# A change to a kernel

A Trainium2 kernel in raw Bass. Each change is traced through the code before it is run; then its result is given, and at the end why.

## The inputs

From the reference program:

~~~python
kernel_name = 'mk_gnn_resnorm_d2_gnn_r8_f32ec6'
~~~

The reference program's inputs, by name, type and shape:

~~~text
x: float32 [6250, 256]
src: int32 [106250]
dst: int32 [106250]
edge_weight1: float32 [106250, 1]
L0_gnn_mW1: float32 [513, 256]
L0_gnn_mb1: float32 [256]
L0_gnn_ln_g: float32 [256]
L0_gnn_ln_b: float32 [256]
L0_gnn_mW2: float32 [256, 256]
L0_gnn_mb2: float32 [256]
L0_gnn_uW1: float32 [512, 256]
L0_gnn_ub1: float32 [256]
L0_gnn_uW2: float32 [256, 256]
L0_gnn_ub2: float32 [256]
L1_gnn_W: float32 [256, 256]
L1_gnn_b: float32 [256]
~~~

## The kernel

This version passes the check below. Parts that the changes do not touch are left out, as marked.

~~~python
import concourse.bass as bass
from concourse import mybir
from contextlib import ExitStack
N = 6250
D = 256
E = 106250
P = 128
H = D // P
LN_EPS = 1e-5
QT = 4
TILES = -(-E // P)
CHUNKS = -(-TILES // P)
FULL = E // P
REST = E - FULL * P
NB = 125
BLOCKS = N // NB
QUADS = -(-(TILES + BLOCKS - 1) // QT)
VISITS = QUADS * QT
ROWS = N + NB
PAD = N
PARTS = 3
CW = D + 1
MW = 264
BUCKETS = BLOCKS + 1
PART_QUADS = (108, QUADS - 108)
PART_ROWS = tuple(n * QT * P for n in PART_QUADS)
CROWS = 2 * P
CTILES = tuple(n // CROWS for n in PART_ROWS)
CVISITS = (270, 275)
CFROM = (0, 270)
CALL = 545
CSLOTS = 5
HCHUNK = 8
HCHUNKS = tuple(n * QT // HCHUNK for n in PART_QUADS)
assert all(t + BLOCKS - 1 <= v for t, v in zip(CTILES, CVISITS)) and HCHUNKS == (54, 56)
ROUND = 1.5 * 2.0 ** 23
MAGIC = 0x5F3759DF
XSLOTS = 4
NEWTON = 3
NEWTON_OPS = 3 + 3 * NEWTON
TILE_QUADS = -(-TILES // QT)
RING = 64
RING_QUADS = RING // QT
BEHIND = BLOCKS - 1
assert RING - BEHIND < 4 * QT
assert BLOCKS * NB == N and REST > 0 and NB + PARTS == P and D == 256
def gnn(nc, x, src, dst, edge_w, mW1, mb1, ln_g, ln_b, mW2, mb2, uW1, ub1, uW2, ub2, W, b, out):
    f32, i32, bf16 = mybir.dt.float32, mybir.dt.int32, mybir.dt.bfloat16
    ALU = mybir.AluOpType
    ACT = mybir.ActivationFunctionType
    AX = mybir.AxisListType
    p_tab = nc.dram_tensor("p_tab", (ROWS, D), f32, kind="Internal").ap()
    rec_tab = nc.dram_tensor("rec_tab", (CHUNKS * P * P, 3), f32, kind="Internal").ap()
    x1_tab = nc.dram_tensor("x1_tab", (ROWS, D), f32, kind="Internal").ap()
    loc_tab = nc.dram_tensor("loc_tab", (1, VISITS * P), bf16, kind="Internal").ap()
    wgt_tab = nc.dram_tensor("wgt_tab", (1, VISITS * P), f32, kind="Internal").ap()
    msg_tab = [nc.dram_tensor(f"msg_tab{i}", (PART_ROWS[i], MW), f32, kind="Internal").ap() for i in range(2)]
    with ExitStack() as ctx:
        def sb(name, shape, dt=f32):
            return ctx.enter_context(nc.sbuf_tensor(name, shape, dt))
        def sem(name):
            return ctx.enter_context(nc.semaphore(name))
# ... lines 63 to 69 left out
        onesf = sb("onesf", [P, P])
        nodes = sb("nodes", [P, NB], bf16)
        w2 = sb("w2", [P, H, D])
        u1 = sb("u1", [P, 2 * H, D])
# ... lines 74 to 80 left out
        ROWS_W = BLOCKS * CW
        BIG_W = BLOCKS * D
        WORK_W = 14800
# ... lines 84 to 95 left out
        vblk, vslot, cblk, crow0 = (vtab[32 * i:32 * i + 1, :] for i in range(4))
        cboff = sb("cboff", [P, CALL])
        esrc = sb("esrc", [P, CHUNKS * P], i32)
        bstb = sb("bstb", [NB, BLOCKS, 6])
# ... lines 100 to 104 left out
        def region(start, size):
            at_[0], at_[1] = start, start + size
        def cut(shape, dt=f32, parts=P):
            n = 1
            for m in shape:
                n *= m
            words = n if dt != bf16 else -(-n // 2)
            ap = arena[:, at_[0]:at_[0] + words]
            at_[0] += words
            assert at_[0] <= at_[1], at_
            ap = ap if dt == f32 else ap.bitcast(dt)[:, 0:n]
            names = "abcd"[:len(shape)]
            ap = ap.rearrange(f"p ({' '.join(names)}) -> p {' '.join(names)}", **dict(zip(names, shape)))
            return ap[0:parts]
# ... lines 119 to 127 left out
        crows_at = at_[0]
        crow = cut([CSLOTS, 2, MW])
        chot = cut([2, 2, NB])
        region(0, ROWS_W)
        loaded = cut([3, CHUNKS, P])
# ... lines 133 to 137 left out
        VCH = -(-VISITS // P)
# ... lines 139 to 148 left out
        cnum = cut([3, max(CVISITS)])
        region(crows_at, CSLOTS * 2 * MW + 2 * 2 * NB)
        w1 = cut([2 * H, D])
        wl = cut([H, D])
# ... lines 153 to 168 left out
        hist = sb("hist", [P, 2, BUCKETS])
        cum = sb("cum", [P, 2, 2, BUCKETS])
        start = sb("start", [P, 2, BUCKETS])
        ccmp = sb("ccmp", [P, 2, BLOCKS])
        clast = sb("clast", [P, 2, 2])
        ctop = sb("ctop", [P, 2, 2])
        bst = sb("bst", [P, 2, QT, 6])
        mom = sb("mom", [P, 2, 5, QT])
        nwt = sb("nwt", [P, 2, 4, QT])
# ... lines 178 to 187 left out
        W_ALL = CHUNKS * P
# ... lines 189 to 196 left out
        ps = ctx.enter_context(nc.psum_tensor("ps", [P, 8, 512], f32))
        PM, PZ, PP, PK, PC = 0, 2, 4, 6, 7
        xrows = big
        def flat(ap):
            return ap.rearrange("p a b -> p (a b)")
        SPLIT = ((0, 112), (112, NB))
        GROUP = 10
        STORES = 32 * (BLOCKS // GROUP)
        NORM_ORDER = (("dve", GROUP, 0), ("act", GROUP, 2), ("dve", 2 * GROUP, 1), ("pool", GROUP, 4), ("act", 2 * GROUP, 3))
        def by_place(rows_, group):
            return rows_[group * GROUP * NB:(group + 1) * GROUP * NB, :].rearrange("(j p) d -> p j d", p=NB)
# ... lines 208 to 216 left out
        s_hoh, s_hist, s_cum, s_base, s_cpick, s_ctile, s_ctab = (
            sem("s_hoh"), sem("s_hist"), sem("s_cum"), sem("s_base"), sem("s_cpick"), sem("s_ctile"), sem("s_ctab"))
        s_cload = [sem(f"s_cload{i}") for i in range(CSLOTS)]
        s_chot, s_cagg, s_cacc, s_clear, s_msgpad = (sem("s_chot"), sem("s_cagg"), sem("s_cacc"), sem("s_clear"),
                                                     sem("s_msgpad"))
        s_pst = [sem("s_pst0"), sem("s_pst1")]
# ... lines 223 to 231 left out
        EDGE = [["staged", "gat0", "gat1", "loc0", "loc1", "wgt0", "wgt1", "hott", "qexp", "pre", "silu", "bst", "mom", "newt",
# ... lines 233 to 235 left out
        BLOCK = [["cols", "colev", "hmm", "hpre", "hid", "hcols", "hcolev", "omm", "oadd", "res", "stat", "mom", "newt", "norm"],
# ... lines 237 to 241 left out
        def steps(eng, n, lag, step, ahead=0, by=2, slots=2):
            lo = max(4, (lag + 3) // by * by)
            hi = (n - ahead) // by * by
            for q in range(-ahead, lo):
                step(q, q % slots)
            with eng.Fori(lo // by, hi // by) as it:
                for k_ in range(by):
                    step(it * by + k_, k_ % slots)
            for q in range(hi, n + lag):
                step(q, q % slots)
        SHARE = ((0, 3), (3, 5), (5, 8), (8, 10))
        SWITCH = PART_QUADS[0]
        def message_loop(eng, step):
            def shared(k_, first, nth):
                return [(first + j, j, nth + j // CSLOTS) for j in range(*SHARE[k_])]
            for q in range(-2, 4):
                step(q, q % 2, [])
# ... lines 259 to 266 left out
            for q in range(QUADS - 4, QUADS + 4):
                step(q, q % 2, shared(q % 4, 260, 260 // CSLOTS) if q < QUADS else [])
        def last_visits(eng, visits):
            first, nth, whole = CFROM[1], CFROM[1] // CSLOTS, CVISITS[1] // 10
            visits([(first + j, j, nth + j // CSLOTS) for j in range(10)])
            with eng.Fori(1, whole) as it:
                visits([(it * 10 + (first + j), j, it * 2 + (nth + j // CSLOTS)) for j in range(10)])
            visits([(v, v, v // CSLOTS) for v in range(first + whole * 10, CALL)])
        def live(q, n):
            return not isinstance(q, int) or 0 <= q < n
        def half_count(q):
            return q // 2 + 1
        def later(q, n):
            return not isinstance(q, int) or q >= n
# ... lines 281 to 300 left out
        def visit_blocks(eng, q, regs):
            eng.load(regs, vblk[:, bass.ds(q * QT, QT)])
            return [eng.snap(reg, min_val=0, max_val=BLOCKS - 1) for reg in regs]
        def tiles_down(eng):
            eng.wait_ge(s_flag, 1)
            return eng.value_load(down_i[0:1, 0:1], min_val=0, max_val=TILES)
        @block.sync
        def _(sp):
# ... lines 309 to 320 left out
            for dest, row in ((b1b[:, :], mb1), (b2f[:, 0, :], mb2),
                              (ub1b[:, :], ub1), (ub2b[:, :], ub2), (blb[:, :], b)):
                row = row if len(row.shape) == 2 else row.rearrange("(a n) -> a n", a=1)
                sp.dma_start(dest, row.to_broadcast([P, D])).then_inc(s_weights, 16)
            for a, row in enumerate((ln_g, ln_b)):
                for h in range(H):
# ... lines 327 to 335 left out
            def pq_step(q, k):
                n = q + XSLOTS - 1
                if live(n, BLOCKS):
                    if later(n, XSLOTS):
                        sp.wait_ge(s_xt, q)
                    for a, z in SPLIT:
                        sp.dma_start(pxin[a:z, (k - 1) % XSLOTS, :], x[bass.ds(n * NB + a, z - a), :])\
                            .then_inc(s_xload[(k - 1) % XSLOTS], 16)
                if live(q - 1, BLOCKS):
                    o = (k - 1) % 2
                    sp.wait_ge(s_prow, q)
                    for a, z in SPLIT:
                        sp.dma_start(p_tab[bass.ds((q - 1) * NB + a, z - a), :], prow[a:z, o, :])\
                            .then_inc(s_pst[o], 16)
            steps(sp, BLOCKS, 1, pq_step, ahead=XSLOTS - 1, by=XSLOTS, slots=XSLOTS)
            sp.wait_ge(s_wsplit, 2)
            sp.dma_start(big[NB:NB + 1, :, :], mW1[2 * D:2 * D + 1, :].unsqueeze(1).to_broadcast([1, BLOCKS, D]))\
                .then_inc(s_wrow, 16)
            whole = VISITS // P
# ... lines 355 to 360 left out
            def place_rows(q, par):
                if later(q, 2):
                    sp.wait_ge(e[0]["qexp"], q - 1)
                sp.dma_start(lrow[0:NB, par, :], loc_tab[:, bass.ds(q * (QT * P), QT * P)].to_broadcast([NB, QT * P]))\
                    .then_inc(e[0][f"loc{par}"], 16)
                sp.dma_start(hott[NB:NB + 1, par, :, :].rearrange("p u n -> p (u n)"),
                             wgt_tab[:, bass.ds(q * (QT * P), QT * P)]).then_inc(e[0][f"wgt{par}"], 16)
            def step_0(q, par, group):
                if live(q + 2, QUADS):
                    place_rows(q + 2, par)
                visits(group)
            load_reg = sp.alloc_register("sp_crow")
            def load_messages(v, slot, part):
                if later(v, CSLOTS):
                    sp.wait_ge(s_cagg, v - CSLOTS + 1)
                sp.load([load_reg], crow0[:, bass.ds(v, 1)])
                first = sp.snap(load_reg, min_val=0, max_val=PART_ROWS[part] - CROWS)
                sp.dma_start(crow[:, slot, :, :].rearrange("p i c -> p (i c)"),
                             msg_tab[part][bass.ds(first, CROWS), :].rearrange("(p i) c -> p (i c)", i=2))\
                    .then_inc(s_cload[slot], 16)
            def added(quads):
                for par in range(2):
                    sp.wait_ge(e[0][f"add{par}"], quads // 2 * (16 * QT))
            def visits(group):
                for v, j, nth in group:
                    if isinstance(v, int) and v == 0:
                        sp.wait_ge(s_ctab, 4 + 4)
                        added(PART_QUADS[0])
                        for first in range(CSLOTS - 1):
                            load_messages(first, first, 0)
                    if not isinstance(v, int) or v + CSLOTS - 1 < CVISITS[0]:
                        load_messages(v + (CSLOTS - 1), (j + CSLOTS - 1) % CSLOTS, 0)
            message_loop(sp, step_0)
            added(QUADS)
            def visits_1(group):
                for v, j, nth in group:
                    load_messages(v, j % CSLOTS, 1)
            last_visits(sp, visits_1)
            def store(g, to, stored):
                held = xrows if stored is s_x1st else rows
                for a, z in SPLIT:
                    sp.dma_start(by_place(to, g)[a:z], held[a:z, g * GROUP:(g + 1) * GROUP, 0:D]).then_inc(stored, 16)
# ... lines 403 to 406 left out
            def load_1(q, par):
                if later(q, 2):
                    sp.wait_ge(k[1]["res"], q - 1)
                sp.dma_start(xin[:, par, :], x1_tab[bass.ds(q * NB, P), :]).then_inc(k[1][f"load{par}"], 16)
            sp.wait_ge(e[1]["acc"], QUADS * QT)
            steps(sp, BLOCKS, 0, load_1)
# ... lines 413 to 417 left out
        def _(pool):
# ... lines 419 to 439 left out
            nc.gpsimd.tensor_copy(identh[:, :], ident[:, :]).then_inc(s_const, 1)
            nc.gpsimd.tensor_copy(nodes[:, :], viota_i[:, 0:NB]).then_inc(s_const, 1)
            with pool.If(tiles_down(pool) > 0):
                pool.wait_ge(f_ready, 5)
                def place(c):
                    nc.gpsimd.tensor_copy(f_slot_i[:, :], f_pos_i[:, bass.ds(c, 1)]).then_inc(f_copied, 1)
                    nc.gpsimd.tensor_copy(f_slot[:, :], f_rec[:, bass.ds(c, 1), :].rearrange("p a d -> p (a d)"))\
                        .then_inc(f_copied, 1)
                    pool.wait_ge(f_copied, 2 * (c + 1))
                    pool.sem_inc(s_turn_pool, 1)
                    pool.indirect_dma_start(
                        out=rec_tab[:, :], out_offset=bass.IndirectOffsetOnAxis(ap=f_slot_i[:, 0:1], axis=0),
                        in_=f_slot[:, :], in_offset=None).then_inc(f_done, 16)
# ... lines 453 to 460 left out
            def gather_0(q, par):
                pool.wait_ge(e[0]["staged"], q + 1)
                if later(q, 2):
                    pool.wait_ge(e[0]["silu"], 2 * (q - 1))
                pool.sem_inc(s_turn_pool, 1)
                for u in range(QT):
                    pool.indirect_dma_start(
                        out=gat[:, par, u, 0:D], out_offset=None, in_=p_tab[:, :],
                        in_offset=bass.IndirectOffsetOnAxis(ap=idx[:, par, u:u + 1], axis=0))\
                        .then_inc(e[0][f"gat{par}"], 16)
            def place_messages(q, par, part):
                pool.wait_ge(e[0]["msg"], 2 * (q + 1))
                pool.wait_ge(e[0]["sidx"], q + 1)
                pool.sem_inc(s_turn_pool, 1)
                for u in range(QT):
                    pool.indirect_dma_start(
                        out=msg_tab[part][:, :], in_=msg[:, par, u, :], in_offset=None,
                        out_offset=bass.IndirectOffsetOnAxis(ap=sidx[:, par, u:u + 1], axis=0))\
                        .then_inc(e[0][f"add{par}"], 16)
            def step_0(q, par, group):
                if live(q + 1, QUADS):
                    gather_0(q + 1, 1 - par)
                if live(q - 3, QUADS):
                    place_messages(q - 3, 1 - par, int(q - 3 >= SWITCH if isinstance(q, int) else len(group) > 0))
# ... lines 485 to 498 left out
            def add_bias(q, par):
                pool.wait_ge(s_mean, q + 1)
                if later(q, 2):
                    pool.wait_ge(k[1]["res"], q - 1)
                    pool.sem_inc(s_turn_pool, 1)
                nc.gpsimd.tensor_tensor(hpre2[0:NB, par, :], hpre[0:NB, par, :], blb[0:NB, :], ALU.add)\
                    .then_inc(s_biased, 1)
# ... lines 506 to 511 left out
        def _(pe):
# ... lines 513 to 520 left out
            def tile_before(tile, prev):
                pe.wait_ge(tile, 4)
                nc.tensor.matmul(ps[:, PK, 0:CHUNKS], nextp[:, :], thi[:, 3, :], start=True, stop=False)
                nc.tensor.matmul(ps[:, PK, 1:CHUNKS], wrap[:, :], thi[:, 3, 0:CHUNKS - 1], start=False, stop=True)\
                    .then_inc(prev, 1)
# ... lines 526 to 530 left out
                def counts(q):
                    pe.wait_ge(f_count, q + 1)
                    nc.tensor.matmul(ps[:, PZ, 0:1], lower[:, :], f_cum[0][:, W_ALL - 1:W_ALL], start=True, stop=True)
                    nc.tensor.matmul(ps[:, PZ, 1:2], onesf[:, :], f_cum[0][:, W_ALL - 1:W_ALL], start=True, stop=True)\
                        .then_inc(f_based, 1)
# ... lines 536 to 538 left out
            HV = VISITS // 2
# ... lines 540 to 567 left out
            def histogram(part, n, par, first, last_):
                pe.wait_ge(s_hoh, n + 1)
                nc.tensor.matmul(ps[:, PP + part, 0:HCHUNK * BUCKETS], ones[:, :],
                                 hoh[:, par, part, :, :].rearrange("p s b -> p (s b)"), start=first, stop=last_)\
                    .then_inc(s_hist, 1)
# ... lines 573 to 606 left out
            def rank(q, par):
                pe.wait_ge(s["oh"], q + 1)
                if later(q, 1):
                    pe.wait_ge(s["base"], q)
                to = ps[:, PK, 0:(QT + 1) * BUCKETS]
                nc.tensor.matmul(to, lowerh[:, :], oh[:, par, :, :].rearrange("p u b -> p (u b)"), start=True, stop=False)
                for u in range(QT):
                    last = nc.tensor.matmul(to[:, (u + 1) * BUCKETS:].rearrange("p (u b) -> p u b", b=BUCKETS), ones[:, :],
                                            oh[:, par, u:u + 1, :].to_broadcast([P, QT - u, BUCKETS]),
                                            start=False, stop=u == QT - 1)
                last.then_inc(s["rank"], 1)
            def norm_columns(q, par):
                pe.wait_ge(s["norm"], q + 1)
                if later(q, 1):
                    pe.wait_ge(s["zev"], 2 * q)
                for h in range(H):
                    for u in range(QT):
                        last = nc.tensor.transpose(ps[:, PZ + h, u * P:(u + 1) * P],
                                                   act[:, par, u, h * P:(h + 1) * P], ident[:, :])
                    last.then_inc(s["ztr"], 1)
            block_regs = [pe.alloc_register(f"pe_block{u}") for u in range(QT)]
            def expand(q, par, blocks_):
                pe.wait_ge(s["hott"], q + 1)
                pe.wait_ge(s[f"wgt{par}"], half_count(q) * 16)
                if later(q, 1):
                    pe.wait_ge(s["pre"], 2 * q)
                for u in range(QT):
                    last = nc.tensor.matmul(ps[:, PP + u // 2, u % 2 * D:(u % 2 + 1) * D], hott[0:NB + 1, par, u, :],
                                            big[0:NB + 1, bass.ds(blocks_[u], 1), :].rearrange("p a d -> p (a d)"),
                                            start=True, stop=True)
                last.then_inc(s["qexp"], 1)
            def main(q, par):
                pe.wait_ge(s["zev"], 2 * (q + 1))
                if later(q, 1):
                    pe.wait_ge(s["msg"], 2 * q)
                for u in range(QT):
                    to = ps[:, PM + u // 2, u % 2 * D:(u % 2 + 1) * D]
                    for h in range(H):
                        nc.tensor.matmul(to, zt[:, par, h, u * P:(u + 1) * P], w2[:, h, :], start=h == 0, stop=False)
                    last = nc.tensor.matmul(to, ones[:, :], b2r[:, :], start=False, stop=True)
                last.then_inc(s["mm"], 1)
# ... lines 648 to 664 left out
            def collect(v, j, nth, bank, banks):
                pe.wait_ge(s_chot, v + 1)
                if later(v, banks):
                    pe.wait_ge(s_cacc, v + 1 - banks)
                for i in range(2):
                    last = nc.tensor.matmul(ps[0:NB, bank, 0:D], chot[:, j % 2, i, :], crow[:, j % CSLOTS, i, 0:D],
                                            start=i == 0, stop=i == 1)
                last.then_inc(s_cagg, 1)
            def visits_1(group):
                for visit in group:
                    collect(*visit, (PK, PC)[visit[1] % 2], 2)
# ... lines 676 to 682 left out
            def columns(q, par):
                if later(q, 2):
                    pe.wait_ge(t["colev"], q - 1)
                for c in range(2 * H):
                    part = (xrows[0:NB, q, c * P:(c + 1) * P] if c < H
                            else rows[0:NB, q, (c - H) * P:(c - H + 1) * P])
                    last = nc.tensor.transpose(ps[:, PZ + par, c * P:c * P + NB], part, ident[0:NB, 0:NB])
                last.then_inc(t["cols"], 1)
            def hidden(q, par):
                pe.wait_ge(t["colev"], q + 1)
                if later(q, 2):
                    pe.wait_ge(t["hpre"], q - 1)
                for c in range(2 * H):
                    last = nc.tensor.matmul(ps[0:NB, PM + par, 0:D], col[:, par, c, 0:NB], u1[:, c, :],
                                            start=c == 0, stop=c == 2 * H - 1)
                last.then_inc(t["hmm"], 1)
            def hidden_columns(q, par):
                pe.wait_ge(t["hid"], q + 1)
                if later(q, 2):
                    pe.wait_ge(t["hcolev"], q - 1)
                for h in range(H):
                    last = nc.tensor.transpose(ps[:, PP + par, h * P:h * P + NB],
                                               hid[0:NB, par, h * P:(h + 1) * P], ident[0:NB, 0:NB])
                last.then_inc(t["hcols"], 1)
            def update(q, par):
                pe.wait_ge(t["hcolev"], q + 1)
                if later(q, 1):
                    pe.wait_ge(t["oadd"], q)
                for h in range(H):
                    last = nc.tensor.matmul(ps[0:NB, PK, par * D:(par + 1) * D], hcol[:, par, h, 0:NB], u2[:, h, :],
                                            start=h == 0, stop=h == H - 1)
                last.then_inc(t["omm"], 1)
            def block_0(q, par):
                if live(q, BLOCKS):
                    columns(q, par)
                if live(q - 1, BLOCKS):
                    hidden(q - 1, 1 - par)
                if live(q - 3, BLOCKS):
                    hidden_columns(q - 3, 1 - par)
                if live(q - 4, BLOCKS):
                    update(q - 4, par)
# ... lines 724 to 728 left out
            def aggregate(q, k_):
                par = k_ % 2
                pe.load(slot_regs, vslot[:, bass.ds(q * QT, QT)])
                at = [pe.snap(reg, min_val=0, max_val=RING - 1) for reg in slot_regs]
                pe.wait_ge(e[1]["hot"], q + 1)
                if not isinstance(q, int) or q < TILE_QUADS:
                    pe.wait_ge(s_ring[k_], (q // 4 + 1) * (16 * QT))
                for u in range(QT):
                    if later(q, 1):
                        pe.wait_ge(e[1]["acc"], (q - 1) * QT + u + 1)
                    nc.tensor.matmul(ps[0:NB, u, 0:CW], same1[:, par, u, :],
                                     ring[:, bass.ds(at[u], 1), :].rearrange("p a c -> p (a c)"),
                                     start=True, stop=True).then_inc(e[1]["agg"], 1)
                    nc.tensor.matmul(ps[:, PK, :], identh[:, :], identh[:, :].unsqueeze(1).to_broadcast([P, QT, P]),
                                     start=True, stop=True)
            pe.wait_ge(s_slots, 5)
# ... lines 745 to 753 left out
            def columns_1(q, par):
                if later(q, 2):
                    pe.wait_ge(t["colev"], q - 1)
                for c in range(H):
                    last = nc.tensor.transpose(ps[:, PZ + par, c * P:c * P + NB],
                                               rows[0:NB, q, c * P:(c + 1) * P], ident[0:NB, 0:NB])
                last.then_inc(t["cols"], 1)
            def project(q, par):
                pe.wait_ge(t["colev"], q + 1)
                if later(q, 2):
                    pe.wait_ge(s_mean, q - 1)
                for c in range(H):
                    last = nc.tensor.matmul(ps[0:NB, PM + par, 0:D], col[:, par, c, 0:NB], wt[:, c, :],
                                            start=c == 0, stop=c == H - 1)
                last.then_inc(t["omm"], 1)
            def block_1(q, par):
                if live(q, BLOCKS):
                    columns_1(q, par)
                if live(q - 1, BLOCKS):
                    project(q - 1, 1 - par)
# ... lines 774 to 777 left out
        def _(ac):
            ac.wait_ge(s_wtr, 1)
            nc.scalar.activation(flat(wt[:, :, :]), ps[:, PK, :], ACT.Copy).then_inc(s_wt, 1)
            def pq_step(q, par):
# ... lines 782 to 788 left out
                if live(q - 1, BLOCKS):
                    ac.wait_ge(s_prow, q)
                    ac.sem_inc(s_turn_act, 1)
                    nc.scalar.activation(big[0:NB, bass.ds(q - 1, 1), :].rearrange("p a d -> p (a d)"),
                                         ps[0:NB, PM + 1 - par, D:2 * D], ACT.Copy).then_inc(s_q1, 1)
            steps(ac, BLOCKS, 1, pq_step, by=4)
            s = e[0]
            def silu(q, par, v):
                ac.wait_ge(s["pre"], 2 * q + v + 1)
                if v == 0 and later(q, 2):
                    ac.wait_ge(s["ztr"], 2 * (q - 1))
                    ac.sem_inc(s_turn_act, 1)
                nc.scalar.activation(act[:, par, 2 * v:2 * v + 2, :], gat[:, par, 2 * v:2 * v + 2, :], ACT.Silu)\
                    .then_inc(s["silu"], 1)
            def norm(q, par):
                ac.wait_ge(s["shift"], q + 1)
                for u in range(QT):
                    last = nc.scalar.activation(act[:, par, u, :], act[:, par, u, :], ACT.Identity,
                                                bias=shift[:, par, u:u + 1], scale=nwt[:, par, 3, u:u + 1])
                last.then_inc(s["norm"], 1)
            def norm_columns(q, par, h):
                ac.wait_ge(s["ztr"], 2 * q + h + 1)
                if h == 0 and later(q, 2):
                    ac.wait_ge(s["mm"], q - 1)
                nc.scalar.activation(zt[:, par, h, :], ps[:, PZ + h, :], ACT.Identity,
                                     bias=gb[:, h, 1:2], scale=gb[:, h, 0:1]).then_inc(s["zev"], 1)
            def message(q, par):
                ac.wait_ge(s["mm"], q + 1)
                if later(q, 2):
                    ac.wait_ge(s[f"add{par}"], half_count(q - 2) * (16 * QT))
                    ac.sem_inc(s_turn_act, 1)
                nc.scalar.activation(msg[:, par, :, D], vkey[:, bass.ds(q * QT, QT)], ACT.Copy).then_inc(s["msg"], 1)
                nc.scalar.activation(msg[:, par, :, 0:D],
                                     ps[:, PM:PM + 2, :].rearrange("p b (u d) -> p (b u) d", u=2), ACT.Silu)\
                    .then_inc(s["msg"], 1)
            def step_0(q, par, group):
                for i in range(2):
                    if live(q - 2, QUADS):
                        norm_columns(q - 2, par, i)
                    if live(q, QUADS):
                        silu(q, par, i)
                if live(q - 1, QUADS):
                    norm(q - 1, 1 - par)
                if live(q - 2, QUADS):
                    message(q - 2, par)
# ... lines 834 to 863 left out
            def block_1(q, par):
# ... lines 865 to 871 left out
                if live(q - 1, BLOCKS):
# ... lines 873 to 877 left out
                    nc.scalar.activation(hpre[0:NB, o, :], ps[0:NB, PM + o, 0:D], ACT.Identity,
                                         scale=cnt[:, 1, bass.ds(q - 1, 1)]).then_inc(s_mean, 1)
            ac.wait_ge(t["cnt"], 2)
            steps(ac, BLOCKS, 1, block_1, by=4)
# ... lines 882 to 887 left out
        def _(dve):
            def split(first, rest, parts, sem_, at):
                left = [first, *rest]
                nc.vector.tensor_copy(parts[0], first).then_inc(sem_, 1)
                for i in range(PARTS - 1):
                    dve.wait_ge(sem_, at + 2 * i + 1)
                    nc.vector.tensor_tensor(left[i + 1], left[i], parts[i], ALU.subtract).then_inc(sem_, 1)
                    dve.wait_ge(sem_, at + 2 * i + 2)
                    nc.vector.tensor_copy(parts[i + 1], left[i + 1]).then_inc(sem_, 1)
# ... lines 897 to 926 left out
            with dve.If(tiles_down(dve) > 0):
# ... lines 928 to 941 left out
                SEQ = 1 + 2 * len(shifts) + 5
                def block_places(q):
                    n = [0]
                    def then(instruction):
                        instruction.then_inc(f_seq, 1)
                        n[0] += 1
                        dve.wait_ge(f_seq, q * SEQ + n[0])
                    then(nc.vector.tensor_scalar(f_mask, f_blk, viota[:, bass.ds(q, 1)], None, ALU.is_equal))
                    for i, d in enumerate(shifts):
                        fr, to = f_mask if i == 0 else f_cum[i % 2], f_cum[(i + 1) % 2]
# ... lines 952 to 972 left out
            HV = VISITS // 2
# ... lines 974 to 1008 left out
            def picked(a):
                return ps[:, 2 * a:2 * a + 2, 0:HV]
            def halves(ap):
                return ap.rearrange("p (a v) -> p a v", a=2)
# ... lines 1013 to 1043 left out
            def bucket_hot(to, first, n):
                return nc.vector.tensor_tensor(to, vsb[:, bass.ds(first, n)].unsqueeze(2).to_broadcast([P, n, BUCKETS]),
                                               nodes[:, 0:BUCKETS].unsqueeze(1).to_broadcast([P, n, BUCKETS]),
                                               ALU.is_equal)
            PART_VISITS = PART_QUADS[0] * QT
            for n in range(10):
# ... lines 1050 to 1086 left out
            for i in range(6):
                d = 1 << i
                fr, to = hist if i == 0 else cum[:, i % 2], cum[:, (i + 1) % 2]
                dve.wait_ge(s_cum, n)
                nc.vector.tensor_copy(to[:, :, 0:d], fr[:, :, 0:d]).then_inc(s_cum, 1)
                nc.vector.tensor_tensor(to[:, :, d:], fr[:, :, d:], fr[:, :, 0:BUCKETS - d], ALU.add).then_inc(s_cum, 1)
                n += 2
            dve.wait_ge(s_cum, n)
            for part in range(2):
                nc.vector.tensor_tensor(start[:, part, :], cum[:, 0, part, :], hist[:, part, :], ALU.subtract)                    .then_inc(s_base, 1)
                nc.vector.tensor_scalar(ctop[:, part, :], tnum[:, 0:2], float(CROWS), float(CROWS - 1),
                                        ALU.mult, ALU.add).then_inc(s_base, 1)
            dve.wait_ge(s_base, 4)
            nc.vector.tensor_copy(base[:, :], start[:, 0, :]).then_inc(s_base, 1)
            dve.wait_ge(s_slots, 6)
            for part in range(2):
                at = 5 + 6 * part
                for c in range(2):
                    nc.vector.tensor_scalar(ccmp[:, c, :], start[:, part, 1:BUCKETS], ctop[:, part, c:c + 1], None, ALU.is_le)\
                        .then_inc(s_base, 1)
                dve.wait_ge(s_base, at + 2)
                nc.vector.tensor_reduce(out=clast[:, part, :], in_=ccmp[:, :, :], axis=AX.X, op=ALU.add).then_inc(s_base, 1)
                dve.wait_ge(s_base, at + 3)
                nc.vector.tensor_scalar(clast[:, part, :], clast[:, part, :], float(BLOCKS - 1), 1.0, ALU.min, ALU.add)\
                    .then_inc(s_base, 1)
                dve.wait_ge(s_base, at + 4)
                nc.vector.tensor_tensor(clast[:, part, :], clast[:, part, :], tnum[:, 0:2], ALU.add).then_inc(s_base, 1)
                dve.wait_ge(s_base, at + 5)
                if part:
                    dve.wait_ge(s_ctile, 1)
                for c in range(2):
                    nc.vector.tensor_scalar(cpick[:, c, 0:CVISITS[part]], viota[:, 0:CVISITS[part]], clast[:, part, c:c + 1],
                                            None, ALU.is_ge).then_inc(s_cpick, 1)
                dve.sem_inc(s_base, 1)
                dve.wait_ge(s_ctile, part + 1)
                tile = ps[:, PK, 0:CVISITS[part]]
                held = [cnum[:, i, 0:CVISITS[part]] for i in range(3)]
                here = slice(CFROM[part], CFROM[part] + CVISITS[part])
                nc.vector.tensor_scalar(held[0], tile, float(CTILES[part] - 1), float(CROWS), ALU.min, ALU.mult)\
                    .then_inc(s_ctab, 1)
                nc.vector.tensor_tensor(held[1], viota[:, 0:CVISITS[part]], tile, ALU.subtract).then_inc(s_ctab, 1)
                nc.vector.tensor_scalar(held[2], tile, float(CTILES[part]), 1.0e6, ALU.is_ge, ALU.mult).then_inc(s_ctab, 1)
                dve.wait_ge(s_ctab, 4 * part + 3)
                nc.vector.tensor_copy(crow0[:, here], held[0][96:97, :])
                nc.vector.tensor_copy(cblk[:, here], held[1][64:65, :])
                nc.vector.scalar_tensor_tensor(out=cboff[:, here], in0=held[1], scalar=float(NB), in1=held[2],
                                               op0=ALU.mult, op1=ALU.add).then_inc(s_ctab, 1)
            nc.vector.memset(msg[:, :, :, CW:MW], 0.0).then_inc(s_msgpad, 1)
            nc.vector.memset(oh[:, :, QT, :], 0.0).then_inc(s_msgpad, 1)
            s = e[0]
            def stage(q, par):
                if later(q, 2):
                    dve.wait_ge(s[f"gat{par}"], half_count(q - 2) * (16 * QT))
                    dve.sem_inc(s_turn_dve, 1)
                nc.vector.tensor_copy(idx[:, par, :], vsrc[:, bass.ds(q * QT, QT)]).then_inc(s["staged"], 1)
            def one_hot(q, par):
                dve.wait_ge(s[f"loc{par}"], half_count(q) * 16)
                if later(q, 2):
                    dve.wait_ge(s["qexp"], q - 1)
                    dve.sem_inc(s_turn_dve, 1)
                nc.vector.tensor_scalar(hott[0:NB, par, :, :].rearrange("p u n -> p (u n)"), lrow[0:NB, par, :],
                                        tnum[0:NB, 0:1], None, ALU.is_equal).then_inc(s["hott"], 1)
            def pre(q, par):
                dve.wait_ge(s[f"gat{par}"], half_count(q) * (16 * QT))
                dve.wait_ge(s["qexp"], q + 1)
                for v in range(2):
                    nc.vector.tensor_tensor(gat[:, par, 2 * v:2 * v + 2, :],
                                            ps[:, PP + v, :].rearrange("p (u d) -> p u d", u=2),
                                            gat[:, par, 2 * v:2 * v + 2, :], ALU.add).then_inc(s["pre"], 1)
            def norm(q, par, beside):
                for u in range(QT):
                    if u % 2 == 0:
                        beside(u // 2)
                        dve.wait_ge(s["silu"], 2 * q + u // 2 + 1)
                    nc.vector.bn_stats(bst[:, par, u, :], act[:, par, u, :]).then_inc(s["bst"], 1)
                beside(2)
                dve.wait_ge(s["bst"], QT * (q + 1))
                m = mom[:, par]
                nc.vector.tensor_tensor(m[:, 0], bst[:, par, :, 1], bst[:, par, :, 4], ALU.subtract).then_inc(s["mom"], 1)
                nc.vector.tensor_tensor(m[:, 1], bst[:, par, :, 1], bst[:, par, :, 4], ALU.add).then_inc(s["mom"], 1)
                nc.vector.tensor_tensor(m[:, 2], bst[:, par, :, 2], bst[:, par, :, 5], ALU.add).then_inc(s["mom"], 1)
                dve.wait_ge(s["mom"], 7 * q + 1)
                nc.vector.scalar_tensor_tensor(out=m[:, 0], in0=m[:, 0], scalar=0.25, in1=m[:, 0],
                                               op0=ALU.mult, op1=ALU.mult).then_inc(s["mom"], 1)
                dve.wait_ge(s["mom"], 7 * q + 3)
                nc.vector.tensor_scalar(m[:, 2], m[:, 2], 1.0 / D, LN_EPS, ALU.mult, ALU.add).then_inc(s["mom"], 1)
                nc.vector.tensor_scalar(m[:, 4], m[:, 1], 0.5, None, ALU.mult).then_inc(s["mom"], 1)
                beside(3)
                dve.wait_ge(s["mom"], 7 * q + 6)
                nc.vector.tensor_tensor(m[:, 3], m[:, 2], m[:, 0], ALU.add).then_inc(s["mom"], 1)
                beside(4)
                dve.wait_ge(s["mom"], 7 * q + 7)
                inverse_root(dve, m[:, 3], [nwt[:, par, i] for i in range(4)], s["newt"], q * NEWTON_OPS,
                             lambda i: beside(i + 5))
                dve.wait_ge(s["newt"], (q + 1) * NEWTON_OPS)
                if later(q, 2):
                    dve.wait_ge(s["norm"], q - 1)
                nc.vector.scalar_tensor_tensor(out=shift[:, par, :], in0=m[:, 4], scalar=-1.0, in1=nwt[:, par, 3],
                                               op0=ALU.mult, op1=ALU.mult).then_inc(s["shift"], 1)
            def place(q, par, part):
                if part == 0:
                    dve.wait_ge(s["rank"], q + 1)
                    if later(q, 1):
                        dve.wait_ge(s["base"], q)
                    nc.vector.tensor_tensor(sel[:, par, :, :], ps[:, PK, 0:QT * BUCKETS]
                                            .rearrange("p (u b) -> p u b", u=QT),
                                            base[:, :].unsqueeze(1).to_broadcast([P, QT, BUCKETS]), ALU.add)\
                        .then_inc(s["sel"], 1)
                elif part == 1:
# ... lines 1196 to 1205 left out
                    dve.wait_ge(s["prod"], q + 1)
                    nc.vector.tensor_reduce(out=posf[:, par, :], in_=sel[:, par, :, :], axis=AX.X, op=ALU.add)\
                        .then_inc(s["posf"], 1)
                else:
                    dve.wait_ge(s["posf"], q + 1)
                    if later(q, 2):
                        dve.wait_ge(s[f"add{par}"], half_count(q - 2) * (16 * QT))
                        dve.sem_inc(s_turn_dve, 1)
                    nc.vector.tensor_copy(sidx[:, par, :], posf[:, par, :]).then_inc(s["sidx"], 1)
            def buckets(q, par):
                if later(q, 2):
                    dve.wait_ge(s["rank"], q - 1)
                    dve.wait_ge(s["prod"], q - 1)
                    dve.sem_inc(s_turn_dve, 1)
                bucket_hot(oh[:, par, 0:QT, :], q * QT, QT).then_inc(s["oh"], 1)
            def step_0(q, par, group):
                o = 1 - par
                def beside(i):
                    if live(q - 2, QUADS):
                        if i in (0, 1):
                            place(q - 2, par, i)
                        elif i in (6, 8, 12):
                            place(q - 2, par, {6: 2, 8: 3, 12: 4}[i])
                    if live(q + 2, QUADS):
                        if i == 2:
                            stage(q + 2, par)
                        elif i == 3:
                            one_hot(q + 2, par)
                    if live(q, QUADS) and i == 10:
                        buckets(q, par)
                    if i in (2, 7, 15) and len(group) > (2, 7, 15).index(i):
                        at = (2, 7, 15).index(i)
                        message_sum(*group[at], to[at], PC)
                if live(q, QUADS):
                    pre(q, par)
                to = visit_rows(group)
                if live(q - 1, QUADS):
                    norm(q - 1, o, beside)
                else:
                    for i in range(5 + 2 + 3 * NEWTON):
                        beside(i)
                if isinstance(q, int) and SWITCH <= q < SWITCH + 4:
                    a, z = (13 * (q - SWITCH), min(BLOCKS, 13 * (q - SWITCH + 1)))
                    nc.vector.memset(rows[0:NB, a:z, :], 0.0).then_inc(s_clear, 1)
            visit_regs = [dve.alloc_register(f"dve_cblk{i}") for i in range(10)]
            def message_hot(v, j, nth):
                dve.wait_ge(s_cload[j % CSLOTS], nth * 16 + 16)
                if later(v, 2):
                    dve.wait_ge(s_cagg, v - 1)
                    dve.sem_inc(s_turn_dve, 1)
                for i in range(2):
                    last = nc.vector.tensor_scalar(chot[:, j % 2, i, :], nodes[:, :], cboff[:, bass.ds(v, 1)],
                                                   crow[:, j % CSLOTS, i, D:D + 1], ALU.add, ALU.is_equal)
                last.then_inc(s_chot, 1)
            def visit_rows(group):
                if not group:
                    return []
                regs = visit_regs[0:len(group)]
                dve.load(regs, cblk[:, bass.ds(group[0][0], len(group))])
                return [rows[0:NB, bass.ds(dve.snap(reg, min_val=0, max_val=BLOCKS - 1), 1), 0:D]
                        .rearrange("p a d -> p (a d)") for reg in regs]
            def message_sum(v, j, nth, row, bank):
                if isinstance(v, int) and v in CFROM:
                    message_hot(v, j, nth)
                if not isinstance(v, int) or v + 1 not in (CFROM[1], CALL):
                    message_hot(v + 1, j + 1, nth + (1 if j % CSLOTS == CSLOTS - 1 else 0))
                dve.wait_ge(s_cagg, v + 1)
                if later(v, 1):
                    dve.wait_ge(s_cacc, v)
                nc.vector.tensor_tensor(row, ps[0:NB, bank, 0:D], row, ALU.add).then_inc(s_cacc, 1)
            def visits_1(group):
                for visit, row in zip(group, visit_rows(group)):
                    message_sum(*visit, row, (PK, PC)[visit[1] % 2])
            message_loop(dve, step_0)
            last_visits(dve, visits_1)
            def hidden(q, par):
                dve.wait_ge(t["hmm"], q + 1)
                if later(q, 2):
                    dve.wait_ge(t["hid"], q - 1)
                nc.vector.tensor_tensor(hpre[0:NB, par, :], ps[0:NB, PM + par, 0:D], ub1b[0:NB, :], ALU.add)\
                    .then_inc(t["hpre"], 1)
            def result(q, par, l):
                row = (xrows if l == 0 else rows)[0:NB, bass.ds(q, 1), 0:D].rearrange("p a d -> p (a d)")
                if l == 0:
                    dve.wait_ge(t["omm"], q + 1)
                    nc.vector.tensor_tensor(hpre2[0:NB, par, :], ps[0:NB, PK, par * D:(par + 1) * D], ub2b[0:NB, :],
                                            ALU.add).then_inc(t["oadd"], 1)
                    dve.wait_ge(t["oadd"], q + 1)
                    nc.vector.scalar_tensor_tensor(out=row, in0=row, scalar=2.0, in1=hpre2[0:NB, par, :],
                                                   op0=ALU.mult, op1=ALU.add).then_inc(t["res"], 1)
                else:
                    dve.wait_ge(s_biased, q + 1)
                    dve.wait_ge(t[f"load{par}"], half_count(q) * 16)
                    nc.vector.scalar_tensor_tensor(out=row, in0=hpre2[0:NB, par, :], scalar=0.0, in1=xin[0:NB, par, :],
                                                   op0=ALU.max, op1=ALU.add).then_inc(t["res"], 1)
                dve.wait_ge(t["res"], q + 1)
                dve.sem_inc(s_turn_dve, 1)
                nc.vector.bn_stats(bstb[:, bass.ds(q, 1), :].rearrange("p a d -> p (a d)"), row).then_inc(t["stat"], 1)
            def block_scales():
                dve.wait_ge(t["stat"], BLOCKS)
                nc.vector.tensor_tensor(momb[:, 0], bstb[:, :, 1], bstb[:, :, 4], ALU.subtract).then_inc(t["mom"], 1)
                nc.vector.tensor_tensor(momb[:, 1], bstb[:, :, 1], bstb[:, :, 4], ALU.add).then_inc(t["mom"], 1)
                nc.vector.tensor_tensor(momb[:, 2], bstb[:, :, 2], bstb[:, :, 5], ALU.add).then_inc(t["mom"], 1)
                dve.wait_ge(t["mom"], 3)
# ... lines 1310 to 1319 left out
            def normalise(q, done, held):
                row = held[0:NB, bass.ds(q, 1), 0:D].rearrange("p a d -> p (a d)")
                nc.vector.tensor_scalar(row, row, momb[:, 1, bass.ds(q, 1)], nwb[:, 3, bass.ds(q, 1)],
                                        ALU.subtract, ALU.mult).then_inc(done, 1)
            t = k[0]
            def block_0(q, par):
                if live(q - 2, BLOCKS):
                    hidden(q - 2, par)
                if live(q - 5, BLOCKS):
                    result(q - 5, 1 - par, 0)
# ... lines 1330 to 1337 left out
            def one_hot_1(q, par):
                if later(q, 2):
                    dve.wait_ge(s["agg"], QT * (q - 1))
                    dve.sem_inc(s_turn_dve, 1)
                for u in range(QT):
                    last = nc.vector.tensor_scalar(same1[:, par, u, :], nodes[:, :], vloc[:, bass.ds(q * QT + u, 1)],
                                                   None, ALU.is_equal)
                last.then_inc(s["hot"], 1)
            block_regs = [dve.alloc_register(f"dve_block{u}") for u in range(QT)]
            def accumulate(q, par):
                to = visit_blocks(dve, q, block_regs)
                for u in range(QT):
                    row = rows[0:NB, bass.ds(to[u], 1), 0:CW].rearrange("p a d -> p (a d)")
                    dve.wait_ge(s["agg"], q * QT + u + 1)
                    if u > 0 or later(q, 1):
                        dve.wait_ge(s["acc"], q * QT + u)
                    nc.vector.tensor_tensor(row, ps[0:NB, u, 0:CW], row, ALU.add).then_inc(s["acc"], 1)
            def step_1(q, par):
                if live(q + 1, QUADS):
                    one_hot_1(q + 1, 1 - par)
                if isinstance(q, int) and q == 0:
                    dve.wait_ge(s_ones, BLOCKS + 1)
                if live(q, QUADS):
                    accumulate(q, par)
# ... lines 1362 to 1368 left out
            def block_1(q, par):
                result(q, par, 1)
# ... lines 1371 to 1377 left out
_INS = ["x", "src", "dst", "edge_weight1", "L0_gnn_mW1", "L0_gnn_mb1", "L0_gnn_ln_g", "L0_gnn_ln_b", "L0_gnn_mW2",
        "L0_gnn_mb2", "L0_gnn_uW1", "L0_gnn_ub1", "L0_gnn_uW2", "L0_gnn_ub2", "L1_gnn_W", "L1_gnn_b"]
def kernel(**inputs):
# ... lines 1381 to 1386 left out
    for name in _INS:
        a = _np.ascontiguousarray(inputs[name])
        arrays[f"in_{name}_dram"] = a
        args.append(nc.dram_tensor(f"in_{name}_dram", a.shape, _mybir.dt.from_np(a.dtype), kind="ExternalInput").ap())
    args.append(nc.dram_tensor("out_0_dram", (N, D), _mybir.dt.float32, kind="ExternalOutput").ap())
# ... lines 1392 to 1395 left out
~~~

## The check

Each version is built for the chip and then run in the instruction-level simulator with its race detector on. The run must end, and the outputs must be finite and agree with the reference within bounds. A version can fail by a data race, a semaphore race, a deadlock, NaN or inf, wrong values, a read of memory that it has not written, or a refusal by the build. The simulator fills memory that was never written with NaN and refuses most reads of bytes that still belong to an earlier tile. The race detector takes semaphore waits and drains, with what follows from them, as order. Queue order serves between TensorE's matmuls and transposes, except in the row-tile case below; on another engine it does not order a compute instruction's write after an earlier compute instruction's read, whatever the distance. It also counts as data races, when nothing orders them, two engines on one PSUM bank and 32-partition quadrant, reads included; two matmuls from different row tiles of one tiling mode into one bank and quadrant; and two Pool instructions in which different Q7 cores both read or both write the same 16 partitions, the cores being counted from each operand's start partition. A wait on an engine's compute instruction covers its earlier compute instructions. Most reads of SBUF or PSUM bytes last written under another tensor's name are refused, padding included.

## Change 1, to the kernel above

~~~diff
--- before.py
+++ after.py
@@ -1139,6 +1139,7 @@
                     dve.wait_ge(s[f"gat{par}"], half_count(q - 2) * (16 * QT))
                     dve.sem_inc(s_turn_dve, 1)
                 nc.vector.tensor_copy(idx[:, par, :], vsrc[:, bass.ds(q * QT, QT)]).then_inc(s["staged"], 1)
+                nc.vector.bn_aggr(cum[:, 0, 0, 0:2], bst[:, par, 0, :])
             def one_hot(q, par):
                 dve.wait_ge(s[f"loc{par}"], half_count(q) * 16)
                 if later(q, 2):
@@ -1253,10 +1254,10 @@
                 if later(v, 2):
                     dve.wait_ge(s_cagg, v - 1)
                     dve.sem_inc(s_turn_dve, 1)
-                for i in range(2):
-                    last = nc.vector.tensor_scalar(chot[:, j % 2, i, :], nodes[:, :], cboff[:, bass.ds(v, 1)],
-                                                   crow[:, j % CSLOTS, i, D:D + 1], ALU.add, ALU.is_equal)
-                last.then_inc(s_chot, 1)
+                nc.vector.scalar_tensor_tensor(out=chot[:, j % 2, :, :], in0=nodes[:, :].unsqueeze(1).to_broadcast([P, 2, NB]),
+                                               scalar=cboff[:, bass.ds(v, 1)],
+                                               in1=crow[:, j % CSLOTS, :, D:D + 1].to_broadcast([P, 2, NB]),
+                                               op0=ALU.add, op1=ALU.is_equal).then_inc(s_chot, 1)
             def visit_rows(group):
                 if not group:
                     return []
~~~

### Trace

1. Hunk 1 adds, in `stage`, a Vector `bn_aggr` reading `bst[:, par, 0, :]` ([128, 6] f32) and writing `cum[:, 0, 0, 0:2]`, with no semaphore. Hunk 2 in `message_hot` replaces two `tensor_scalar` by one `scalar_tensor_tensor` writing `chot[:, j % 2, :, :]`, reading `nodes`, `cboff` and column D of `crow[:, j % CSLOTS, :, :]`, and incrementing `s_chot` by 1.

2. Hunk 2, values. Before, for each i: (`nodes` + `cboff[v]`) is_equal `crow[.., i, D]`. After: in0 is `nodes` broadcast to [128, 2, 125], the scalar is `cboff[v]` with add, and in1 is `crow[:, slot, :, D:D+1]` broadcast to [128, 2, 125] with is_equal. Element (i, n) is the same comparison. Both tensor inputs start at partition 0 in SBUF, and `cboff` is a [P, 1] scalar, so operands are legal and share a quadrant.

3. Hunk 2, order. The waits on `s_cload` and, for v >= 2, `s_cagg` at v - 1 stay in front. For v = 0 `s_chot` reaches 1, for v = 1 it reaches 2, and for v = 544 it reaches 545; `collect` waits for v + 1. Formerly only the second instruction incremented, so the count per visit is unchanged. The slot index for v = 7 is j % 5 = 2 on both sides. This hunk closes clean.

4. Hunk 1, the output. Is anything still using `cum`? The last printed reads are in `start` = `cum[:, 0]` - `hist`, whose `s_base` increments are followed by `dve.wait_ge(s_base, 4)`. Those reads are finished, and the table is dead by the message loop. The overwritten bytes harm nobody printed. Repeated `bn_aggr` writes to the same two words are all by one engine, whose queue order alone does not order them.

5. Hunk 1, the input. Who writes `bst` before the first read? The printed writer is `nc.vector.bn_stats(bst[:, par, u, :], ...)` in `norm`, and norm runs as `norm(q - 1, o, beside)` only when `live(q - 1, QUADS)`. `bst` is its own tensor, `sb("bst", [P, 2, QT, 6])`; the block phase uses the separate `bstb`.

6. First trips. `message_loop` begins `for q in range(-2, 4): step(q, q % 2, [])`.
   - q = -2, par = 0: `live(-3)` is false, so the else branch runs `beside(0..15)`. At i = 2, `live(0, QUADS)` holds and `stage(0, 0)` issues `bn_aggr` on `bst[:, 0, 0, :]`. No `norm` has been called.
   - q = -1, par = 1: `stage(1, 1)` reads `bst[:, 1, 0, :]`, equally untouched.
   - q = 0, par = 0: `live(-1)` is false, so `stage(2, 0)` reads slot 0, still untouched.
   - q = 1, par = 1: `norm(0, 0)` writes slot 0 for the first time; `stage(3, 1)` reads slot 1, still unwritten.
   - q = 2: `stage(4, 0)` reads what `norm(0, 0)` wrote, with `wait_ge(s["bst"], 4)` passed at q = 1.
   So four reads precede the first write of their bytes. No printed line initialises `bst`: the nearby memsets cover `msg[:, :, :, CW:MW]` and `oh[:, :, QT, :]` only.

7. A middle trip, q = 100, par = 0. `stage(102, 0)` reads slot 0 from `norm(98)`, complete. The next write of slot 0 is `norm(100)` in step 101; between them step 100 waits on `s["mom"]` for later Vector instructions, which covers the `bn_aggr`. The last staging, `stage(QUADS - 1, ..)`, follows the same pattern.

8. Is the early read ordered against the first write? In step 0 `bn_aggr` reads slot 0. In step 1 `bn_stats` writes it after `wait_ge(s["silu"], 1)`, which follows from `pre(0)`, issued before that `bn_aggr`. `pre(1)` waits for `qexp` >= 2, which depends on `one_hot(1)` of step -1. No printed wait covers the `bn_aggr`, and Vector queue order does not order a write after a read, so a data race stands here too. It comes three steps after the unwritten read of step -2.

9. Could NaN reach an output? The result goes only to dead `cum` words, so outputs would remain right; the defect is the read itself.

10. Weighing: hunk 2 is equivalent. The unwritten read of `bst[:, 0, 0, :]` at q = -2 is certain on every schedule and met first, ahead of the step-1 race. The forecast is a failure by reading memory never written, with the race the alternative should that read be tolerated.

Verdict before the run: it reads memory that it has not written, or goes out of bounds (chance of passing: 4 in 100).

### Result

The version read memory that it had not written, or went out of bounds.

~~~text
RuntimeError: Attempt to read data for sbuf tensor bst (id: 48) accessed memory that's uninitialized
~~~

## Trying a fix

Step 6 found the fault: the message's `bst` is the input of the added `bn_aggr`, first read by `stage(0, 0)` at q = -2. The repair skips quads 0 to 3, whose slots have no statistics yet; this also removes the read raced in step 8.

~~~diff
--- before.py
+++ after.py
@@ -1140,5 +1140,6 @@
                     dve.sem_inc(s_turn_dve, 1)
                 nc.vector.tensor_copy(idx[:, par, :], vsrc[:, bass.ds(q * QT, QT)]).then_inc(s["staged"], 1)
-                nc.vector.bn_aggr(cum[:, 0, 0, 0:2], bst[:, par, 0, :])
+                if later(q, 4):
+                    nc.vector.bn_aggr(cum[:, 0, 0, 0:2], bst[:, par, 0, :])
             def one_hot(q, par):
                 dve.wait_ge(s[f"loc{par}"], half_count(q) * 16)
~~~

The first guarded read, `stage(4, 0)` at step 2, finds slot 0 written by `norm(0, 0)` and its `bst` count awaited. The `mom` waits of `norm(1, 1)` then cover it before `norm(2, 0)` rewrites the slot, and later trips repeat this. No semaphore count changes. What remains is the merged `scalar_tensor_tensor` in `message_hot`, which the early stop may not have reached; its broadcasts and count look sound. Chance of passing: 89 in 100.

The patched version passed the check.

The run confirms that no unwritten `bst` read remains and passes the fused `scalar_tensor_tensor` along with it; the patched version was not run on a chip. The guard cures the fault without adding a wait. It gives up the `bn_aggr` of the first four quads. In `norm`, after `dve.wait_ge(s["bst"], QT * (q + 1))`, the instruction could run for every quad.

## Why change 1 failed

The rule is the checker's: a Vector instruction's read of SBUF memory never written is refused, whether or not its result is used. Before the change, the printed reads of `bst` stood only in `norm`, behind its wait on `s["bst"]`.

On a chip the printed code shows no harm: whatever the read returned would go into two words of `cum`, whose last printed readers finish before `dve.wait_ge(s_base, 4)` passes.

The trace in hindsight. Step 6 decided it: its count of four reads that precede the first write of their bytes holds.

Step 8's "so a data race stands here too" rests on left-out lines. If the TensorE `step_0` issues `rank(0)`, which waits for `s["oh"]`, before `expand(1)`, then the wait on `qexp` would already cover that `bn_aggr`. No run settles this: the refusal came first, and the patched version has no `bn_aggr` before step 2.

The patched version bears out steps 2 and 3, since it keeps the fused `scalar_tensor_tensor`. It also agrees with step 7, whose order by the `mom` waits serves the reads that are left.

To carry over. When an instruction is added to a pipelined stage that runs ahead, trace its lead-in trips, negative q included, and find the first write of each slot it reads, even where its result is unused.
